# A change to a kernel

A Trainium2 kernel in raw Bass. Each change is traced through the code before it is run; then its result is given, and at the end why.

## The inputs

From the reference program:

~~~python
kernel_name = 'mk_adaln_d2_jaxref_r8_2d658a'
~~~

The reference program's inputs, by name, type and shape:

~~~text
L0_attn_x: float32 [2, 512, 256]
L0_attn_W_rvk: float32 [768, 256]
L0_attn_W_out: float32 [256, 256]
L0_attn_time_decay: float32 [256]
L0_attn_time_first: float32 [256]
L0_ffn_w_router: float32 [256, 32]
L0_ffn_corr_bias: float32 [32]
L0_ffn_gate_w: float32 [32, 256, 176]
L0_ffn_up_w: float32 [32, 256, 176]
L0_ffn_down_w: float32 [32, 176, 256]
L0_ffn_sh_gate_w: float32 [256, 352]
L0_ffn_sh_up_w: float32 [256, 352]
L0_ffn_sh_down_w: float32 [352, 256]
L0_c: float32 [2, 256]
L0_wmod: float32 [256, 1536]
L1_attn_w1: float32 [320, 256]
L1_attn_b1: float32 [320]
L1_attn_conv_w: float32 [320, 320, 4]
L1_attn_conv_b: float32 [320]
L1_attn_wa: float32 [320, 320]
L1_attn_ba: float32 [320]
L1_attn_wx: float32 [320, 320]
L1_attn_bx: float32 [320]
L1_attn_lam: float32 [320]
L1_attn_w2: float32 [256, 320]
L1_attn_b2: float32 [256]
L1_ffn_W1: float32 [1024, 256]
L1_ffn_W2: float32 [256, 1024]
L1_ffn_W3: float32 [1024, 256]
L1_c: float32 [2, 256]
L1_wmod: float32 [256, 1536]
~~~

## The kernel

This version passes the check below. Parts that the changes do not touch are left out, as marked.

~~~python
from contextlib import ExitStack
import numpy as np
import concourse.bass as bass
from concourse import mybir
F32 = mybir.dt.float32
F32R = mybir.dt.float32r
F16 = mybir.dt.float16
BF16 = mybir.dt.bfloat16
I32 = mybir.dt.int32
U32 = mybir.dt.uint32
ALU = mybir.AluOpType
ACT = mybir.ActivationFunctionType
AX = mybir.AxisListType
P = 128
B = 2
S = 512
C = 256
CT = C // P
NT = B * S // P
TB = S // P
# ... lines 21 to 24 left out
TOPK = 6
# ... lines 26 to 36 left out
R = 320
RT = 3
R_ROWS = [P, P, R - 2 * P]
TAPS = 4
PAD = 3
SW = S + 2 * PAD
CONV_K = [(i, 2 * k) for i in range(2) for k in range(TAPS)] + [(2, 0), (2, 4)]
H = 1024
HT = H // P
GATE_ORDER = ((3, 4), (0, 1, 2)), ((0, 1, 2), (3, 4))
GATE_PASSES = (0, 0, (0, 1)), (1, 0, (0, 1)), (0, 1, (0, 1)), (0, 0, (2,)), (1, 0, (2,))
EPS = 1e-5
BIG = 3.0e38
NONE = -1.0e30
START = -1.0e38
(P_TD, P_TF, P_B1, P_CB, P_BA, P_BX, P_LAM, P_C0, P_C1, P_TOK, P_J, P_ZERO) = (
    0, 2, 4, 7, 10, 13, 17, 20, 24, 28, 36, 37)
P_COLS = 40
K_ID, K_TRI, K_HAD, K_IOTA, K_THR = 0, P, 2 * P, 3 * P, 4 * P
K_COLS = 4 * P + G
SA, CA, GA, SB, CB, GB = range(6)
# ... lines 58 to 63 stand in the diff
RVK_COUNT = [{i: 3 * CT * b + RVK_ORDER[b].index((c, i)) + 1 for i in range(3)} for b in range(B) for c in range(CT)]
def two_layers(nc, x_in, small, consts, wmod0, wmod1, w_rvk, w_out, w_router, corr_bias,
               w_gu, w_dn, w_shgu, w_shdn, w_1, w_conv, w_gates, w_2, w_f13, w_f2, out):
    mod_dram = nc.dram_tensor("mod_dram", (B, 6 * C), F32, kind="Internal").ap()
    modg_dram = nc.dram_tensor("modg_dram", (B, C), F32, kind="Internal").ap()
    h2_dram = nc.dram_tensor("h2_dram", (B * S, C), F32, kind="Internal").ap()
    x1_dram = nc.dram_tensor("x1_dram", (P, NT * C), F32, kind="Internal").ap()
    y_dram = nc.dram_tensor("y_dram", ((TOPK + 1) * B * S, C), F32, kind="Internal").ap()
    with ExitStack() as ctx:
        def sb(name, shape, dt=F32):
            return ctx.enter_context(nc.sbuf_tensor(name, shape, dt))
        def sb_at(name, shape):
            at = -(-nc.sbuf_base // 32) * 32
            return sb(name, shape), at
        def rounded(name, at, *shape):
            return nc.alloc_sbuf_tensor_at(name, [P, *shape], F32R, offset=at)[(slice(None),) * (1 + len(shape))]
        def sem(name):
            return ctx.enter_context(nc.semaphore(name))
        bank = [ctx.enter_context(nc.psum_tensor(f"bank{i}", [P, 512], F32)) for i in range(8)]
# ... lines 83 to 191 left out
        YG = 4
# ... lines 193 to 199 left out
        fhw, fhl = [tiles(v[:, 0:HT * S], HT) for v in conv_mem]
        fhh = tiles(conv_mem[1][:, HT * S:2 * HT * S], HT)
# ... lines 202 to 207 left out
        X2 = take1(NT * C).rearrange("p (t c) -> p t c", t=NT)
        w2w, w2l, w2h = parts("w2", RT * C, RT)
        gatew, gatel, gateh = parts("gate", RT * 2 * R, RT)
        f2w, f2l = [tiles(v, HT) for v in take1(HT * C, "f2l")]
        f2t, f2h = [tiles(v, HT) for v in take1(HT * C, "f2h")]
# ... lines 213 to 218 left out
        yg_w = [m[0] if i < 2 else m for i, m in enumerate(yg_mem)]
        yg = [tiles(m, TOPK) for m in yg_w]
        rS, iS, aS, a2 = [tiles(m[:, 0:RT * S], RT) for m in yg_w]
# ... lines 222 to 228 left out
        tmp1 = [tile_mem[:, i * S:(i + 1) * S] for i in (2, 3)]
        w1h = rounded("w1h", tile_mem_at + 4 * 4 * S, CT, R)
        ga1 = tile_mem[:, 4 * S + CT * R:4 * S + CT * R + B * C].rearrange("p (b n) -> p b n", b=B)
        gb1 = gb0
# ... lines 233 to 246 left out
        wm1_in, w1_in, conv_in, gate_in, w2_in, f13_in, f2_in, out_out = [sem(n) for n in (
            "wm1_in", "w1_in", "conv_in", "gate_in", "w2_in", "f13_in", "f2_in", "out_out")]
        act_step, dve_step, pool_step = sem("act_step"), sem("dve_step"), sem("pool_step")
# ... lines 250 to 263 left out
            "gbraw_ready", "garaw_ready", "gacol_ready", "wt_ready", "wgT_done")]
        yT_ready = sem("yT_ready")
        proj_done = sem("proj_done")
        wg_ready, half_done = sem("wg_ready"), sem("half_done")
        x_done = sem("x_done")
        logit_done, score_ready = sem("logit_done"), sem("score_ready")
        mask_ready, rank_done = sem("mask_ready"), sem("rank_done")
        ej_ready, ejT_done, eoff_ready = sem("ej_ready"), sem("ejT_done"), sem("eoff_ready")
        onehot_ready, onehot_used = sem("onehot_ready"), sem("onehot_used")
        onehot_j_ready = sem("onehot_j_ready")
        tile_token_ready = sem("tile_token_ready")
# ... lines 275 to 280 stand in the diff
        comb_done = sem("comb_done")
        w1_done, h1_ready, conv_done = sem("w1_done"), sem("h1_ready"), sem("conv_done")
        gates_done, gates_ready, a_ready, a2_ready, mult_ready, hs_ready = [sem(n) for n in (
            "gates_done", "gates_ready", "a_ready", "a2_ready", "mult_ready", "hs_ready")]
        had_done, had_ready, f2_ready = sem("had_done"), sem("had_ready"), sem("f2_ready")
        mhalf_ready, sp_ready, pads_ready, ix_ready, a2min_ready = [sem(n) for n in (
            "mhalf_ready", "sp_ready", "pads_ready", "ix_ready", "a2min_ready")]
        hT_whole, h1_whole, hc_whole = sem("hT_whole"), sem("h1_whole"), sem("hc_whole")
        (w1_high, w1_low, conv_high, conv_low, gate_high, gate_low, w2_high, w2_low, f13_high, f13_low,
         f2_high, f2_low, hT_low, h1_low, hc_high, hc_low, hs_high, hs_low, fhid_high, fhid_low) = [sem(n) for n in (
             "w1_high", "w1_low", "conv_high", "conv_low", "gate_high", "gate_low", "w2_high", "w2_low",
             "f13_high", "f13_low", "f2_high", "f2_low", "hT_low", "h1_low", "hc_high", "hc_low",
             "hs_high", "hs_low", "fhid_high", "fhid_low")]
        ones_ready = sem("ones_ready")
        fps_done, fsil_ready, fhid_ready = sem("fps_done"), sem("fsil_ready"), sem("fhid_ready")
        def counter(eng, s):
            n = [0]
            def step(ins):
                ins.then_inc(s, 1)
                n[0] += 1
                return n[0]
            def settle(k=None):
                eng.wait_ge(s, n[0] if k is None else k)
# ... lines 304 to 309 left out
        def _(sp_):
# ... lines 311 to 333 left out
            for b in range(B):
                sp_.dma_start(gb0[:, b, :], modg_dram[b:b + 1, :].to_broadcast([P, C])).then_inc(modB_in[0], 16)
# ... lines 336 to 342 left out
            for b in range(B):
                sp_.wait_ge(x_done, b + 1)
# ... lines 345 to 357 left out
            for b in range(B):
                half = slice(b * TB * C, (b + 1) * TB * C)
                sp_.dma_start(X2.rearrange("p t c -> p (t c)")[:, half], x1_dram[:, half]).then_inc(x1_in, 16)
            def pick(t):
                src = y_dram.rearrange("(k t p) c -> t p k c", k=TOPK + 1, p=P)[t, :, 1:TOPK + 1, :]
                sp_.dma_start(yg[t % YG], src).then_inc(yg_in[t % YG], 16)
# ... lines 364 to 367 left out
            for k in range(0, HT, 4):
                sp_.dma_start(f2w[:, k:k + 4, :], w_f2[:, k:k + 4, :]).then_inc(f2_in, 16)
# ... lines 370 to 374 left out
            for b in range(B):
                src = mod_dram[b:b + 1, GA * C:(GA + 1) * C].to_broadcast([P, C])
                sp_.dma_start(ga1[:, b, :], src).then_inc(modB_in[1], 16)
            for i in range(RT):
                sp_.dma_start(gatew[:, i, :], w_gates[:, i, :]).then_inc(gate_in, 16)
            sp_.wait_ge(comb_done, NT)
            for b in range(B):
                src = mod_dram[b:b + 1, GB * C:(GB + 1) * C].to_broadcast([P, C])
                sp_.dma_start(gb1[:, b, :], src).then_inc(modB_in[1], 16)
            for k in range(CT):
# ... lines 385 to 394 stand in the diff
                for _ in range(n):
                    pe.matmul(dst, ident, ident, start=True, stop=True)
            def mod_columns(chunks):
                for n in chunks:
                    for j in range(CT * n, CT * (n + 1)):
                        for k in range(CT):
                            mm = pe.matmul(bank[COL_BANK][:, B * j:B * (j + 1)], wm0[:, k, j * P:(j + 1) * P],
                                           silc[:, B * k:B * (k + 1)], start=(k == 0), stop=(k == CT - 1))
                mm.then_inc(modT_done, 1)
            def gate_row(n):
# ... lines 405 to 423 left out
            def mod_cols(chunks, row, rows, at=5):
                pe.wait_ge(modrow_ready, rows)
                for n in chunks:
                    for h in range(CT):
                        j = CT * n + h
                        mm = pe.transpose(bank[at][:, B * j:B * (j + 1)], row[:, j * P:(j + 1) * P], ident[0:B, 0:B])
                mm.then_inc(modT_done, 1)
            def transposes(n, b, wait_free, banks=(0, 1)):
# ... lines 432 to 434 left out
                for c in range(CT):
                    for t in range(TB):
                        mm = pe.transpose(bank[banks[c]][:, t * P:(t + 1) * P], norm[:, b * TB + t, c * P:(c + 1) * P], ident)
# ... lines 438 to 444 left out
            def preload_x(b, banks):
                for t in range(TB):
                    pe.matmul(bank[banks[t // 2]][:, (t % 2) * C:(t % 2 + 1) * C], ident, X[:, b * TB + t, :],
                              start=(t % 2 == 0), stop=False, skip_group_check=True)
            def project(b, banks):
                for t in range(TB):
                    for k in range(CT):
                        mm = pe.matmul(bank[banks[t // 2]][:, (t % 2) * C:(t % 2 + 1) * C],
# ... lines 453 to 456 left out
                mm.then_inc(proj_done, 1)
# ... lines 458 to 499 left out
            for b in range(B):
                transposes(B + b, b, (x_done, b) if b else None, LN2_BANKS[b])
# ... lines 502 to 517 left out
            def shared_out(b, banks, ts):
                for t in ts:
                    for k in range(SHT):
                        mm = pe.matmul(bank[banks[t // 2]][:, (t % 2) * C:(t % 2 + 1) * C],
                                       sh_hid[0:SH_ROWS[k], k, t * P:(t + 1) * P], shdn[0:SH_ROWS[k], k, :],
                                       start=(k == 0), stop=(k == SHT - 1))
                if ts[-1] == TB - 1:
                    mm.then_inc(shy_done, 1)
            pe.wait_ge(sh_in, 32)
            pe.wait_ge(x_done, B)
# ... lines 528 to 629 left out
            for h in range(HT):
                mm = pe.matmul(bank[(6, 7, 2, 3)[h // 2]][:, (h % 2) * C:(h % 2 + 1) * C],
                               con[:, K_HAD:K_HAD + P], f2w[:, h, :], start=True, stop=True)
                if h % 2:
                    mm.then_inc(had_done, 1)
            def products(*groups):
                for i, (wi, xi) in enumerate(((0, 0), (1, 0), (0, 1))):
                    for dst, w, x, w_first, waits, done in groups:
                        for k, pair in enumerate(zip(w[wi], x[xi])):
                            for at, signal, count in waits.get(i, ()):
                                if at == k:
                                    pe.wait_ge(signal, count)
                            lhs, rhs = pair if w_first else pair[::-1]
                            mm = pe.matmul(dst, lhs, rhs, start=(i == 0 and k == 0), stop=(i == 2 and k == len(w[0]) - 1),
                                           skip_group_check=len(groups) > 1)
                        if i == 2 and done is not None:
                            mm.then_inc(done, 1)
            def both(h, l, get):
                return get(h), get(l)
            def hidden1(b):
# ... lines 650 to 653 left out
                waits = {0: [(k, hT_ready, CT * (4 + b) + k + 1) for k in range(CT)], 1: [(0, w1_low, 1)],
                         2: [(k, hT_low, CT * b + k + 1) for k in range(CT)]}
                products(*[(bank[2 + m][0:R_ROWS[m], :],
                            both(w1h, w1l, lambda v: [v[:, k, m * P:m * P + R_ROWS[m]] for k in range(CT)]),
                            both(xh, xl, lambda v: [v[:, k, :] for k in range(CT)]),
                            True, waits if m == 0 else {}, w1_done) for m in range(RT)])
            def conv(b, ms):
                pe.wait_ge(conv_high, 1)
                for m in ms:
                    if b and m == 1:
                        pe.wait_ge(gates_ready, 2 * RT)
                    waits = {0: [(k, h1_ready, RT * b + i + 1) for k, (i, o) in enumerate(CONV_K) if o == 0],
                             1: [(0, conv_low, 1)],
                             2: [(k, h1_low, RT * b + i + 1) for k, (i, o) in enumerate(CONV_K) if o == 0]}
                    products((bank[(7, 5, 6)[m]][0:R_ROWS[m], :],
                              both(convh, convl, lambda v: [v[:, k, m * P:m * P + R_ROWS[m]] for k in range(len(CONV_K))]),
                              both(h1h, h1l, lambda v: [v[i][:, o:o + S] for i, o in CONV_K]),
                              True, waits if m == ms[0] else {}, conv_done))
            def gates(b):
                pe.wait_ge(gate_high, 1)
                waits = {(0, 0): [(hc_high, RT * b + 1)], (0, 1): [(hc_high, RT * b + 2)],
# ... lines 675 to 677 left out
                for i, ms in enumerate(GATE_ORDER[b]):
                    if b == 0 and i:
                        pe.wait_ge(h1_whole, 2 * RT)
                    if b and i:
                        pe.wait_ge(hc_whole, RT * 2)
                    for p, (w, x, ks) in enumerate(GATE_PASSES):
                        for m in ms:
                            for k in ks:
                                if i == 0 and m == ms[0]:
                                    for signal, count in waits[p, k]:
                                        pe.wait_ge(signal, count)
                                mm = pe.matmul(bank[2 + m][:, :], (gateh, gatel)[w][:, k, m * P:(m + 1) * P],
                                               (hch, hcl)[x][:, k, :], start=(p == 0 and k == 0), stop=(p == 4),
# ... lines 691 to 710 stand in the diff
                    n = HT * b + pair[-1]
                    if n >= 3:
                        pe.wait_ge(fhid_ready, n - 2)
                    waits = {0: [(0, f13_high, CT)] + [(k, hT_ready, CT * (6 + b) + k + 1) for k in range(CT)],
                             1: [(0, f13_low, CT)], 2: [(k, hT_low, CT * (2 + b) + k + 1) for k in range(CT)]}
# ... lines 716 to 747 stand in the diff
            act.wait_ge(par_in, 32)
            act.activation(silc[:, :], par[:, P_C0:P_C0 + 8], ACT.Silu).then_inc(silc_ready, 1)
            step(act.activation(wneg[:, :], par[:, P_TD:P_TD + CT], ACT.Exp))
            settle()
            step(act.activation(wneg[:, :], wneg[:, :], ACT.Copy, scale=-1.0))
            def modulated(n, b, layer, sh, sc, banks=(0, 1)):
                if n in (0, 2, 4):
                    act.wait_ge(modcol_ready, n // 2 + 1)
                if layer == 1:
                    for dst, done in (([xh[:, c, :] for c in range(CT)], hT_ready),
                                      ([xw[:, c, :] for c in range(CT)], hT_whole)):
                        for c in range(CT):
                            if done is hT_ready:
                                act.wait_ge(normT_done, CT * n + c + 1)
                            act.activation(dst[c], bank[banks[c]][:, :], ACT.Identity,
# ... lines 763 to 765 left out
                for c in range(CT):
                    act.wait_ge(normT_done, CT * n + c + 1)
                    dst = hT[:, c, b * S:(b + 1) * S]
                    act.activation(dst, bank[banks[c]][:, :], ACT.Identity, bias=modcol[:, layer, CT * sh + c, b:b + 1],
# ... lines 770 to 794 left out
            def late_columns():
                act.wait_ge(modT_done, 2)
                src = bank[COL_BANK]
                w = CT * B
                act.activation(gb_raw, src[0:B, 256:256 + C], ACT.Copy).then_inc(gbraw_ready, 1)
                act.activation(gacol[:, 0, :], src[:, w * GA:w * (GA + 1)], ACT.Copy).then_inc(garaw_ready, 1)
                dst = modcol[:, 0, :, :].rearrange("p j b -> p (j b)")
                act.activation(dst[:, w * SB:w * (SB + 1)], src[:, w * SB:w * (SB + 1)], ACT.Copy)
                act.activation(dst[:, w * CB:w * (CB + 1)], src[:, w * CB:w * (CB + 1)], ACT.Identity, bias=1.0)\
# ... lines 804 to 839 left out
            for sh, sc in ((SA, CA), (SB, CB)):
                w = CT * B
                dst = modcol[:, 1, :, :].rearrange("p j b -> p (j b)")
                act.activation(dst[:, w * sh:w * (sh + 1)], bank[4][:, w * sh:w * (sh + 1)], ACT.Copy)
                ins = act.activation(dst[:, w * sc:w * (sc + 1)], bank[4][:, w * sc:w * (sc + 1)], ACT.Identity, bias=1.0)
            ins.then_inc(modcol_ready, 1)
            def keep_x(b):
# ... lines 847 to 850 left out
                ins.then_inc(x_done, 1)
# ... lines 852 to 878 left out
            def shared_copy(b, banks):
# ... lines 880 to 882 left out
                for h in range(2):
                    dst = shared_y[:, b * TB + 2 * h:b * TB + 2 * h + 2, :].rearrange("p t c -> p (t c)")
                    ins = act.activation(dst, bank[banks[h]][:, :], ACT.Copy)
# ... lines 886 to 927 left out
            for i, k in enumerate((6, 7, 2, 3)):
                act.wait_ge(had_done, i + 1)
                act.activation(f2t[:, 2 * i:2 * i + 2, :].rearrange("p h c -> p (h c)"), bank[k][:, :], ACT.Copy)\
                   .then_inc(had_ready, 1)
            def recur_hidden(b):
                if b:
                    act.wait_ge(conv_done, RT)
                for dst, done in ((h1h, h1_ready), (h1w, h1_whole)):
                    for m in range(RT):
# ... lines 937 to 939 left out
                        places = [dst[m][0:n, PAD:PAD + S]]
                        if m == 2:
                            places.append(dst[m][64:128, PAD - 2:PAD - 2 + S])
# ... lines 943 to 955 left out
            def gate_sigmoids(b):
                if b:
                    act.wait_ge(proj_done, 3)
# ... lines 959 to 961 left out
                outs = ((rS[:, 0, :], 0, P_BA, 0), (rS[:, 1, :], 1, P_BA + 1, 0),
                        (iS[:, 0, :], 2, P_BX, 0), (iS[:, 1, :], 3, P_BX + 1, 0),
                        (rS[0:64, 2, :], 4, P_BA + 2, 0), (iS[0:64, 2, :], 4, P_BX + 2, 64))
                for dst, m, k, p0 in sorted(outs, key=lambda v: order.index(v[1])):
                    act.wait_ge(gates_done, 5 * b + order.index(m) + 1)
                    n = dst.shape[0]
                    act.activation(dst, bank[2 + m][p0:p0 + n, :], ACT.Sigmoid, bias=par[p0:p0 + n, k:k + 1])\
                       .then_inc(gates_ready, 1)
            def decays(b):
                act.wait_ge(gates_ready, 2 * RT * (b + 1))
                act.wait_ge(sp_ready, 1)
                for dst, row, done in ((a2, 5, a2_ready), (aS, 4, a_ready)):
                    for m in range(RT):
                        n = R_ROWS[m]
                        act.activation(dst[0:n, m, :], rS[0:n, m, :], ACT.Exp, scale=sp[0:n, row, m:m + 1]).then_inc(done, 1)
            def roots(b):
                act.wait_ge(a2min_ready, 2 * (b + 1))
                for v in (a2[:, 0:2, :], a2[0:64, 2, :]):
                    act.activation(v, v, ACT.Sqrt, bias=1.0, scale=-1.0).then_inc(mult_ready, 1)
            def recur_high(b):
                for m in range(RT):
                    n = R_ROWS[m]
                    act.wait_ge(hs_ready, RT * b + m + 1)
                    act.activation(hsh[0:n, m, :], iS[0:n, m, :], ACT.Copy).then_inc(hs_high, 1)
            def ffn_high(b, h):
                n = HT * b + h
                act.wait_ge(fhid_ready, n + 1)
                act.activation(fhh[:, h, :], fhw[:, h, :], ACT.Copy).then_inc(fhid_high, 1)
            def ffn_silu(b, extra=None):
                for h in range(HT):
                    n = HT * b + h
                    act.wait_ge(fps_done, 2 * n + 1)
                    if n >= 2:
                        act.wait_ge(fhid_ready, n - 1)
                    act.activation(fsil[n % 2], bank[2 + 2 * (n % 3)][:, :], ACT.Silu).then_inc(fsil_ready, 1)
                    if b and h == 1:
                        act.wait_ge(proj_done, 5)
                    if h:
                        ffn_high(b, h - 1)
                    if extra:
                        extra(h)
                ffn_high(b, HT - 1)
# ... lines 1004 to 1008 left out
            conv_out(0)
            modulated(5, 1, 1, SA, CA)
            recur_hidden(1)
            for k in range(CT):
                weight_high(f13h[:, k, :], f13w[:, k, :], (f13_in, 16 * 2 * CT), f13_high)
            gate_sigmoids(0)
            decays(0)
            roots(0)
            recur_high(0)
            conv_out(1)
# ... lines 1019 to 1025 stand in the diff
        def _(pool):
            step, settle = counter(pool, pool_step)
            def inverse_root(n):
                ts = slice((n % B) * TB, (n % B + 1) * TB)
                pool.wait_ge(ve_ready, n + 1)
                if n == 0:
                    pool.wait_ge(mhalf_ready, 1)
                pool.tensor_tensor(rstd[:, ts], ve[:, ts], mhalf[:, ts], ALU.pow).then_inc(rstd_ready, 1)
            for n in range(B):
                inverse_root(n)
            for n in range(B, 2 * B):
# ... lines 1037 to 1071 left out
            for v in h1l + h1h:
                for cols in (slice(0, PAD), slice(PAD - 2 + S, SW)):
                    ins = pool.tensor_copy(v[:, cols], zero.to_broadcast([P, cols.stop - cols.start]))
# ... lines 1075 to 1079 left out
        def _(dve):
# ... lines 1081 to 1096 left out
            step(ts_(didx[:, :], didx[:, :], par[:, P_J:P_J + 1], None, ALU.add))
            def mod_cols(layer, pairs, n):
                dve.wait_ge(modT_done, n + 1)
                for sh, sc in pairs:
                    w = CT * B
                    dst = modcol[:, layer, :, :].rearrange("p j b -> p (j b)")
                    dve.tensor_copy(dst[:, w * sh:w * (sh + 1)], bank[5][:, w * sh:w * (sh + 1)])
                    ins = ts_(dst[:, w * sc:w * (sc + 1)], bank[5][:, w * sc:w * (sc + 1)], 1.0, None, ALU.add)
                ins.then_inc(modcol_ready, 1)
            def gate_floor(g, sign, size, done=None):
                step(stt(size, g, -1.0, g, ALU.mult, ALU.max))
                settle()
                ts_(sign, g, 0.0, 2.0, ALU.is_ge, ALU.mult)
                step(ts_(size, size, 0.25, None, ALU.max))
                settle()
                if done is None:
                    return step(stt(g, sign, -1.0, size, ALU.add, ALU.mult))
                stt(size, sign, -1.0, size, ALU.add, ALU.mult).then_inc(done, 1)
            def norm_stats(t, src):
                step(dve.bn_stats(out=stats[:, t, :], in_=src(t)))
# ... lines 1117 to 1121 left out
            def x2(t):
                return X2[:, t, :]
            def sum_stats(b):
                for t in range(TB):
                    if t % 2 == 0:
                        dve.wait_ge((half_done, proj_done)[t // 2], b + 1)
                    norm_stats(b * TB + t, x_sum)
            def variance(n, src, stats_done=False):
                b = n % B
                tiles = range(b * TB, (b + 1) * TB)
                if not stats_done:
                    for t in tiles:
                        norm_stats(t, src)
# ... lines 1135 to 1138 left out
                ts_(ve[:, b * TB:(b + 1) * TB], mv[:, b * TB:(b + 1) * TB, 1], EPS, None, ALU.add).then_inc(ve_ready, 1)
            def normalise(n, src):
# ... lines 1141 to 1143 left out
                for t in range((n % B) * TB, (n % B + 1) * TB):
                    ins = ts_(norm[:, t, :], src(t), mv[:, t, 0:1], rstd[:, t:t + 1], ALU.subtract, ALU.mult)
                ins.then_inc(norm_ready, 1)
            def layer_norm(n, src, stats_done=False):
                variance(n, src, stats_done)
                normalise(n, src)
            def residual(x, b, gate, done, free, tmp, banks=(0, 1)):
                dve.wait_ge(proj_done, done)
                g = gate.unsqueeze(1).to_broadcast([P, 2, C])
                for h in range(2):
                    step(tt(tmp[h].rearrange("p (t c) -> p t c", t=2),
                            bank[banks[h]][:, :].rearrange("p (t c) -> p t c", t=2), g, ALU.mult))
                settle()
                for h in range(2):
                    v = x[:, b * TB + 2 * h:b * TB + 2 * h + 2, :]
                    ins = tt(v, v, tmp[h].rearrange("p (t c) -> p t c", t=2), ALU.add)
                ins.then_inc(x_done, 1)
                dve.wait_ge(x_done, free)
            def exponents(u):
# ... lines 1163 to 1169 left out
                step(dve.tensor_tensor_scan(O[:, 1:S + 1], wneg[:, c:c + 1].to_broadcast([P, S]), k, START,
                                            ALU.add, ALU.max))
# ... lines 1172 to 1174 left out
                stt(mz[u % 2], k, par[:, P_TF + c:P_TF + c + 1], O[:, 0:S], ALU.add, ALU.subtract)\
                    .then_inc(exparg_ready, 1)
            def sums(u):
# ... lines 1178 to 1181 left out
                weighted = step(tt(Bv, a2_, v, ALU.mult))
                step(dve.tensor_tensor_scan(Q[:, 1:S + 1], a1, a2_, 0.0, ALU.mult, ALU.add))
                settle(weighted)
                step(dve.tensor_tensor_scan(PP[:, 1:S + 1], a1, Bv, 0.0, ALU.mult, ALU.add))
                dve.wait_ge(exp_ready, 4 * u + 4)
                settle()
                step(tt(a2_, r, PP[:, 0:S], ALU.mult))
                step(tt(r, r, Q[:, 0:S], ALU.mult))
                settle()
                tt(r, r, m, ALU.add).then_inc(den_ready, 1)
                tt(m, m, v, ALU.mult).then_inc(v_used, 1)
                dve.wait_ge(v_used, u + 1)
                step(tt(a2_, a2_, m, ALU.add))
            def outputs(u):
# ... lines 1196 to 1198 left out
                step(tt(r, r, inv, ALU.mult))
                settle()
                step(stt(inv, r, -2.0, inv, ALU.add, ALU.mult))
                dve.wait_ge(sig_ready, u + 1)
                step(tt(num, num, sig[u % 2], ALU.mult))
                settle()
                dve.wait_ge(rvk_done, 3 * CT * (b + 1))
                stt(hT[:, c, b * S:(b + 1) * S], num, -1.0, inv, ALU.mult, ALU.mult).then_inc(yT_ready, 1)
# ... lines 1207 to 1230 left out
            def choose(b):
                dve.wait_ge(score_ready, b + 1)
                ts = slice(b * TB, (b + 1) * TB)
                step(tt(sfc[:, ts, :], scores[:, ts, :], cbias[:, :].unsqueeze(1).to_broadcast([P, TB, E]), ALU.add))
                settle()
                f4 = sfc[:, ts, :].rearrange("p t (g a b) -> p (t g a) b", g=G, a=2)
                fl = lambda v: v[:, ts].rearrange("p t g a -> p (t g a)")
# ... lines 1238 to 1240 left out
                tt(m1[:, ts], hi2[:, ts, :, 0], hi2[:, ts, :, 1], ALU.max)
                tt(m2[:, ts], hi2[:, ts, :, 0], hi2[:, ts, :, 1], ALU.min)
                step(tt(m3[:, ts], lo2[:, ts, :, 0], lo2[:, ts, :, 1], ALU.max))
                settle()
                step(tt(m2[:, ts], m2[:, ts], m3[:, ts], ALU.max))
                settle()
                step(tt(gsx[:, ts, 0:G], m1[:, ts], m2[:, ts], ALU.add))
# ... lines 1248 to 1255 left out
                step(ts_(gmask[:, ts], grep[:, ts, 0:G], -0.5 * BIG, None, ALU.is_lt))
                settle()
                step(ts_(gpen[:, ts], gmask[:, ts], -1.0, -NONE, ALU.add, ALU.mult))
                f3 = sfc[:, ts, :].rearrange("p t (g a) -> p t g a", g=G)
                bc = lambda v: v[:, ts].unsqueeze(3).to_broadcast([P, TB, G, EG])
                x3 = sfx[:, ts, 0:E].rearrange("p t (g a) -> p t g a", g=G)
                step(tt(x3, f3, bc(gmask), ALU.mult))
                settle()
                step(tt(x3, x3, bc(gpen), ALU.add))
# ... lines 1265 to 1271 left out
                step(ts_(mask[:, ts, :], srep[:, ts, 0:E], -0.5 * BIG, None, ALU.is_lt))
                settle()
                dve.tensor_copy(mask16[:, ts, :], mask[:, ts, :]).then_inc(mask_ready, 1)
# ... lines 1275 to 1280 left out
            def shared_hidden(b, ms):
                for m in ms:
# ... lines 1283 to 1286 left out
                    tt(sh_hid[0:k, m, :], sh_sil[0:k, :], bank[3 + 2 * m][0:k, :], ALU.mult).then_inc(shhid_ready, 1)
# ... lines 1288 to 1290 left out
            step(tt(cmp8[:, :, :], bank[1][:, 0:E].unsqueeze(2).to_broadcast([P, E, G]),
                    con[:, K_THR:K_THR + G].unsqueeze(1).to_broadcast([P, E, G]), ALU.is_gt))
            settle()
            step(dve.tensor_reduce(ntile[:, :], cmp8[:, :, :], AX.X, ALU.add))
            settle()
            step(dve.tensor_tensor_scan(incl[:, :], onesE[:, :], ntile[:, :], 0.0, ALU.mult, ALU.add))
            settle()
            step(ts_(last_quad[:, :], incl[0:1, E - 1:E], -1.0, None, ALU.add))
# ... lines 1299 to 1302 left out
            step(ts_(base[:, :], base[:, :], float(P), 1.0, ALU.mult, ALU.add))
            dve.tensor_reduce(ej[:, :], ejcmp[:, :], AX.X, ALU.add).then_inc(ej_ready, 1)
            settle()
            shared_hidden(0, range(1, 2))
            step(tt(pos[:, :, :], bank[0][:, 0:NT * E].rearrange("p (t e) -> p t e", t=NT),
                    base[:, :].unsqueeze(1).to_broadcast([P, NT, E]), ALU.add))
            settle()
            step(tt(pos[:, :, :], pos[:, :, :], mask[:, :, :], ALU.mult))
# ... lines 1311 to 1314 left out
            step(ts_(pidx[:, :, :], ptop[:, :, :], -1.0, 0.0, ALU.add, ALU.max))
# ... lines 1316 to 1321 left out
            def onehots_j(t):
# ... lines 1323 to 1325 left out
                tt(onehot_j[:, t % TB * TOPK:(t % TB + 1) * TOPK, :],
                   iota16[:, 0:SLOT_TILES + 1].unsqueeze(1).to_broadcast(shape),
                   pflt[:, 0, t, 0:TOPK].unsqueeze(2).to_broadcast(shape), ALU.is_equal).then_inc(onehot_j_ready, 1)
# ... lines 1329 to 1333 left out
            for t in range(NT):
                if t + 2 < NT:
                    onehots_j(t + 2)
                for k in range(TOPK):
                    if n >= OS:
                        dve.wait_ge(onehot_used, n - OS + 1)
                    ts_(onehot_s[:, n % OS, :], iota16[:, :], pflt[:, 1, t, k:k + 1], float(2 ** k), ALU.is_equal, ALU.mult)\
# ... lines 1341 to 1353 left out
            def tile_hidden(q, r):
                dve.wait_ge(sil_ready, 4 * q + (r + 1))
                tt(hid[r % 2], sil[r % 2], bank[2 + r % 2][:, M:2 * M], ALU.mult).then_inc(hid_ready, 1)
# ... lines 1357 to 1391 left out
            def choice_weights(ks):
                eq, eqs = srep[:, :, 0:E], sfx[:, :, 0:E]
                for k in ks:
                    step(tt(eq, pos[:, :, :], ptop[:, :, k:k + 1].to_broadcast([P, NT, E]), ALU.is_equal))
                    settle()
                    step(tt(eqs, eq, scores[:, :, :], ALU.mult))
                    settle()
                    step(dve.tensor_reduce(wk[:, :, k], eqs, AX.X, ALU.add))
# ... lines 1400 to 1404 left out
            def decay_rates():
                dve.wait_ge(act_step, 6)
                step(tt(sp[:, 3, :], sp[:, 3, :], sp[:, 1, :], ALU.add))
                settle()
                ts_(sp[:, 4, :], sp[:, 3, :], -8.0, None, ALU.mult)
                ts_(sp[:, 5, :], sp[:, 3, :], -16.0, None, ALU.mult).then_inc(sp_ready, 1)
            def combine(*ts):
                dve.wait_ge(shy_ready, ts[-1] // TB + 1)
                for k in range(TOPK):
                    for t in ts:
# ... lines 1415 to 1417 left out
                        last = step(stt(acc, yg[t % YG][:, k, :], wk[:, t, k:k + 1], acc, ALU.mult, ALU.add))
                        settle(last - len(ts) + 1)
                for t in ts:
                    last = step(tt(shared_y[:, t, :], shared_y[:, t, :], gb0[:, t // TB, :], ALU.mult))
                    settle(last - len(ts) + 1)
                for t in ts:
                    settle(last - len(ts) + 1 + ts.index(t))
                    tt(X2[:, t, :], X2[:, t, :], shared_y[:, t, :], ALU.add).then_inc(comb_done, 1)
                dve.wait_ge(comb_done, ts[-1] + 1)
            def gated_input(b):
                dve.wait_ge(a2_ready, RT * (b + 1))
                for v in (a2[:, 0:2, :], a2[0:64, 2, :]):
                    ts_(v, v, 1.0, None, ALU.min).then_inc(a2min_ready, 1)
                dve.wait_ge(gates_ready, 2 * RT * (b + 1))
                for rows, ms in ((P, slice(0, 2)), (64, slice(2, 3))):
# ... lines 1433 to 1462 stand in the diff
                settle()
            def input_low(n):
                for c in range(CT):
                    dve.wait_ge(hT_whole, CT * (n - 4) + c + 1)
                    low_part(xl[:, c, :], xw[:, c, :], xh[:, c, :]).then_inc(hT_low, 1)
            def modulated1(n, b, sh, sc):
                for dst, done in ((xh, hT_ready), (xw, hT_whole)):
                    for c in range(CT):
                        dve.wait_ge(normT_done, CT * n + c + 1)
                        ts_(dst[:, c, :], bank[c][:, :], modcol[:, 1, CT * sc + c, b:b + 1],
                            modcol[:, 1, CT * sh + c, b:b + 1], ALU.mult, ALU.add).then_inc(done, 1)
            def hidden_low(b):
                for m in range(RT):
                    dve.wait_ge(h1_whole, RT * b + m + 1)
                    places = [(slice(0, R_ROWS[m]), slice(PAD, PAD + S))]
                    if m == 2:
                        places.append((slice(64, P), slice(PAD - 2, PAD - 2 + S)))
# ... lines 1480 to 1487 stand in the diff
                    low_part(dst, hc[0:n, m, :], hch[0:n, m, :]).then_inc(hc_low, 1)
            def recur_low(b):
                for m in range(RT):
                    n = R_ROWS[m]
                    dve.wait_ge(hs_high, RT * b + m + 1)
                    low_part(hsl[0:n, m, :], iS[0:n, m, :], hsh[0:n, m, :]).then_inc(hs_low, 1)
            def ffn_low(b, h):
                dve.wait_ge(fhid_high, HT * b + h + 1)
                low_part(fhl[:, h, :], fhw[:, h, :], fhh[:, h, :]).then_inc(fhid_low, 1)
            def ffn_hidden(b, extra=None):
                for h in range(HT):
                    n = HT * b + h
                    dve.wait_ge(fsil_ready, n + 1)
                    dve.wait_ge(fps_done, 2 * n + 2)
                    if b and h == 0:
                        dve.wait_ge(proj_done, 5)
                    tt(fhw[:, h, :], fsil[n % 2], bank[3 + 2 * (n % 3)][:, :], ALU.mult).then_inc(fhid_ready, 1)
# ... lines 1505 to 1508 left out
                ffn_low(b, HT - 1)
# ... lines 1510 to 1529 left out
            layer_norm(5, x2, stats_done=True)
            dve.tensor_copy(hsl[64:65, 2, :], par[64:65, P_ZERO:P_ZERO + 1].to_broadcast([1, S]))
            dve.tensor_copy(hsh[64:65, 2, :], onesE[64:65, 0:1].to_broadcast([1, S])).then_inc(ones_ready, 1)
            weight_low(gatel, gatew, gateh, (gate_high, 1), gate_low)
            conv_low_part(0)
            input_low(5)
            hidden_low(1)
            weight_low(w2l, w2w, w2h, (w2_high, 1), w2_low)
            gate_floor1(ga1, 16 * B)
            for k in range(CT):
                weight_low(f13l[:, k, :], f13w[:, k, :], f13h[:, k, :], (f13_high, k + 1), f13_low)
# ... lines 1541 to 1568 stand in the diff
    return q + (r + d) // 4, (r + d) % 4
def _cols(a, rows=P):
    n = -(-a.shape[0] // rows) * rows
    padded = np.zeros((n,) + a.shape[1:], a.dtype)
    padded[:a.shape[0]] = a
    return np.ascontiguousarray(np.moveaxis(padded.reshape((n // rows, rows) + a.shape[1:]), 0, 1))
def _flat(a):
    return np.ascontiguousarray(a.reshape(a.shape[0], -1))
def _hadamard(n):
    h = np.ones((1, 1), np.float32)
    while h.shape[0] < n:
        h = np.block([[h, h], [h, -h]])
    return h
def _lay_out(i):
# ... lines 1583 to 1606 left out
    conv = np.concatenate([taps[:, :2].reshape(P, 2 * TAPS, R),
# ... lines 1608 to 1612 left out
    return {
# ... lines 1614 to 1623 left out
        "w_conv": conv,
# ... lines 1625 to 1638 left out
~~~

## The check

Each version is built for the chip and then run in the instruction-level simulator with its race detector on. The run must end, and the outputs must be finite and agree with the reference within bounds. A version can fail by a data race, a semaphore race, a deadlock, NaN or inf, wrong values, a read of memory that it has not written, or a refusal by the build. The simulator fills memory that was never written with NaN and refuses most reads of bytes that still belong to an earlier tile.

## Change 1, to the kernel above

~~~diff
--- before.py
+++ after.py
@@ -58,6 +58,8 @@
 MOD_BANKS = 0, 1, 4
 COL_BANK = 5
 RES_BANKS = (0, 1), (2, 3)
+LAST_PIECES = range(2), range(2, 3), range(3, 4)
+OUT_BANKS = (6, 7)
 LN2_BANKS = (5, 7), (0, 1)
 ROW_BANKS = (5, 7), (0, 1)
 RVK_ORDER = [[(c, i) for i in order for c in range(CT)] for order in ((0, 1, 2), (0, 2, 1))]
@@ -275,6 +277,7 @@
         gidx_ready, didx_ready = sem("gidx_ready"), sem("didx_ready")
         shps_done, shsil_ready, shhid_ready = sem("shps_done"), sem("shsil_ready"), sem("shhid_ready")
         shy_done, shy_ready = sem("shy_done"), sem("shy_ready")
+        last_done, last_ready = sem("last_done"), sem("last_ready")
         tx_done, xgT_ready, gu_done, sil_ready, hid_ready, th_done, hidT_ready, dn_done, y_ready = [
             sem(n) for n in ("tx_done", "xgT_ready", "gu_done", "sil_ready", "hid_ready", "th_done",
                              "hidT_ready", "dn_done", "y_ready")]
@@ -385,10 +388,13 @@
                 for h in range(2):
                     sp_.dma_start(f13w[:, k, h * H:(h + 1) * H], w_f13[:, k, h * H:(h + 1) * H]).then_inc(f13_in, 16)
             ov = out.rearrange("(t p) c -> p t c", p=P)
-            for b in range(B):
-                sp_.wait_ge(x_done, 2 * B + b + 1)
-                sp_.dma_start(ov[:, b * TB:(b + 1) * TB, :], X2[:, b * TB:(b + 1) * TB, :]).then_inc(out_out, 16)
-            sp_.wait_ge(out_out, 16 * B)
+            sp_.wait_ge(x_done, 2 * B + 1)
+            sp_.dma_start(ov[:, 0:TB, :], X2[:, 0:TB, :]).then_inc(out_out, 16)
+            for i, ts in enumerate(LAST_PIECES):
+                sp_.wait_ge(last_ready, i + 1)
+                part = slice(TB + ts[0], TB + ts[-1] + 1)
+                sp_.dma_start(ov[:, part, :], X2[:, part, :]).then_inc(out_out, 16)
+            sp_.wait_ge(out_out, 16 * (1 + len(LAST_PIECES)))
         @block.tensor
         def _(pe):
             def keep_busy(n, dst):
@@ -691,20 +697,20 @@
                                                skip_group_check=True)
                             if p == 4:
                                 mm.then_inc(gates_done, 1)
-            def project3(data, w, free, waits, ts=range(TB)):
+            def project3(data, w, free, waits, ts=range(TB), banks=(0, 1), pieces=None):
                 if free:
                     pe.wait_ge(*free)
                 for t in ts:
-                    products((bank[t // 2][:, (t % 2) * C:(t % 2 + 1) * C], w, data(t), False,
-                              waits if t == ts[0] else {}, proj_done if t == TB - 1 else None))
-            def recur_out(b, free):
+                    products((bank[banks[t // 2]][:, (t % 2) * C:(t % 2 + 1) * C], w, data(t), False,
+                              waits if t == ts[0] else {}, pieces or (proj_done if t == TB - 1 else None)))
+            def recur_out(b, free, banks=(0, 1)):
                 pe.wait_ge(ones_ready, 1)
                 pe.wait_ge(w2_high, 1)
                 rows = (P, P, R_ROWS[2] + 1)
                 project3(lambda t: both(hsh, hsl, lambda v: [v[0:rows[k], k, t * P:(t + 1) * P] for k in range(RT)]),
                          both(w2h, w2l, lambda v: [v[0:rows[k], k, :] for k in range(RT)]), free,
                          {0: [(k, hs_high, RT * b + k + 1) for k in range(RT)], 1: [(0, w2_low, 1)],
-                          2: [(k, hs_low, RT * b + k + 1) for k in range(RT)]})
+                          2: [(k, hs_low, RT * b + k + 1) for k in range(RT)]}, banks=banks)
             def ffn_in(b, hs_):
                 x = both(xh, xl, lambda v: [v[:, k, :] for k in range(CT)])
                 for pair in [(h,) for h in hs_] if hs_[0] else [(0, 1)] + [(h,) for h in hs_[2:]]:
@@ -716,32 +722,31 @@
                     products(*[(bank[2 + 2 * ((HT * b + h) % 3) + up][:, :],
                                 both(f13h, f13l, lambda v: [v[:, k, up * H + h * P:up * H + (h + 1) * P] for k in range(CT)]),
                                 x, True, waits if h == 0 and up == 0 else {}, fps_done) for h in pair for up in range(2)])
-            def ffn_out(b, free, ts):
+            def ffn_out(b, free, ts, pieces=None):
                 waits = {0: [(0, f2_high, 1)] + [(k, fhid_high, HT * b + k + 1) for k in range(HT)],
                          1: [(0, f2_low, 1)], 2: [(k, fhid_low, HT * b + k + 1) for k in range(HT)]}
                 project3(lambda t: both(fhh, fhl, lambda v: [v[:, k, t * P:(t + 1) * P] for k in range(HT)]),
-                         both(f2h, f2l, lambda v: [v[:, k, :] for k in range(HT)]), free, waits if ts[0] == 0 else {}, ts)
+                         both(f2h, f2l, lambda v: [v[:, k, :] for k in range(HT)]), free, waits if ts[0] == 0 else {}, ts, pieces=pieces)
             transposes(4, 0, (shy_ready, 2))
             hidden1(0)
             conv(0, range(RT))
             transposes(5, 1, (hT_whole, CT))
             hidden1(1)
             gates(0)
-            conv(1, range(2))
+            conv(1, range(RT))
             recur_out(0, (hT_whole, CT * 2))
-            conv(1, range(2, RT))
             gates(1)
             transposes(6, 0, (x_done, 3))
             pe.wait_ge(gates_ready, 2 * RT * B)
-            ffn_in(0, range(6))
-            recur_out(1, (hT_whole, CT * 3))
-            ffn_in(0, range(6, HT))
-            ffn_out(0, (x_done, 4), range(2))
+            ffn_in(0, range(HT))
+            recur_out(1, (fhid_ready, 6), OUT_BANKS)
+            ffn_out(0, (hT_whole, CT * 3), range(2))
             transposes(7, 1, (fhid_ready, HT), (4, 5))
             ffn_out(0, None, range(2, TB))
             pe.wait_ge(hT_whole, CT * 4)
+            pe.wait_ge(x_done, 4)
             ffn_in(1, range(HT))
-            ffn_out(1, (x_done, 5), range(TB))
+            ffn_out(1, (x_done, 5), range(TB), last_done)
         @block.scalar
         def _(act):
             step, settle = counter(act, act_step)
@@ -1019,7 +1024,7 @@
             weight_high(f2h, f2w, (f2_ready, 1), f2_high)
             gate_sigmoids(1)
             decays(1)
-            ffn_silu(0, lambda h: h == 1 and roots(1) or h == 3 and recur_high(1))
+            ffn_silu(0, lambda h: h == 2 and roots(1) or h == 4 and recur_high(1))
             modulated(7, 1, 1, SB, CB, (4, 5))
             ffn_silu(1)
         @block.gpsimd
@@ -1433,30 +1438,33 @@
                     ins = tt(iS[0:rows, ms, :], iS[0:rows, ms, :], hc[0:rows, ms, :], ALU.mult)
                 ins.then_inc(ix_ready, 1)
             def recurrence(b):
+                recurrence_inputs(b)
+                recurrence_scans(b)
+            def recurrence_inputs(b):
                 dve.wait_ge(ix_ready, b + 1)
                 dve.wait_ge(mult_ready, 2 * (b + 1))
                 for rows, ms in ((P, slice(0, 2)), (64, slice(2, 3))):
-                    last = step(tt(iS[0:rows, ms, :], iS[0:rows, ms, :], a2[0:rows, ms, :], ALU.mult))
+                    step(tt(iS[0:rows, ms, :], iS[0:rows, ms, :], a2[0:rows, ms, :], ALU.mult))
+            def recurrence_scans(b):
                 settle()
                 dve.wait_ge(a_ready, RT * (b + 1))
                 for m in range(RT):
                     n = R_ROWS[m]
                     dve.tensor_tensor_scan(iS[0:n, m, :], aS[0:n, m, :], iS[0:n, m, :], 0.0, ALU.mult, ALU.add)\
                        .then_inc(hs_ready, 1)
-            def hadamard_adds():
+            def hadamard_adds(*ws):
                 dve.wait_ge(had_ready, 4)
-                src, dst = f2t, f2w
-                for w in (1, 2, 4):
+                for w in ws:
+                    src, dst = (f2w, f2t) if w == 2 else (f2t, f2w)
+                    settle()
                     s5 = src.rearrange("p (i a j) c -> p i a (j c)", a=2, j=w)
                     d5 = dst.rearrange("p (i a j) c -> p i a (j c)", a=2, j=w)
                     ins = [tt(d5[:, :, 0, :], s5[:, :, 0, :], s5[:, :, 1, :], ALU.add),
                            tt(d5[:, :, 1, :], s5[:, :, 0, :], s5[:, :, 1, :], ALU.subtract)]
                     if w < 4:
                         step(ins[1])
-                        settle()
                     else:
                         ins[1].then_inc(f2_ready, 1)
-                    src, dst = dst, src
             def gate_floor1(v, loaded):
                 dve.wait_ge(modB_in[1], loaded)
                 gate_floor(v.rearrange("p b n -> p (b n)"), *tmp1)
@@ -1480,8 +1488,8 @@
                     for rows, cols in places:
                         ins = low_part(h1l[m][rows, cols], h1w[m][rows, cols], h1h[m][rows, cols])
                     ins.then_inc(h1_low, 1)
-            def conv_low_part(b):
-                for m in range(RT):
+            def conv_low_part(b, ms=range(RT)):
+                for m in ms:
                     n = R_ROWS[m]
                     dve.wait_ge(hc_whole, RT * b + m + 1)
                     dst = hcl[:, m, :] if m < 2 else hch[64:P, m, :]
@@ -1541,28 +1549,41 @@
             gated_input(0)
             recurrence(0)
             recur_low(0)
-            hadamard_adds()
+            hadamard_adds(1)
+            conv_low_part(1, range(2))
+            hadamard_adds(2)
+            conv_low_part(1, range(2, RT))
+            hadamard_adds(4)
             residual(X2, 0, ga1[:, 0, :], 3, 3, tmp1)
             layer_norm(6, x2)
-            conv_low_part(1)
             weight_low(f2l, f2w, f2h, (f2_high, 1), f2_low)
             modulated1(6, 0, SB, CB)
             input_low(6)
             gated_input(1)
             def other_sequence(h):
-                if h == 1:
-                    recurrence(1)
+                if h == 2:
+                    recurrence_inputs(1)
                 if h == 3:
+                    recurrence_scans(1)
+                if h == 4:
                     recur_low(1)
-                if h == 5:
-                    residual(X2, 1, ga1[:, 1, :], 4, 4, tmp1)
             ffn_hidden(0, other_sequence)
+            residual(X2, 1, ga1[:, 1, :], 4, 4, tmp1, OUT_BANKS)
             layer_norm(7, x2)
             gate_floor1(gb1, 32 * B)
             residual(X2, 0, gb1[:, 0, :], 5, 5, tmp1)
             input_low(7)
             ffn_hidden(1)
-            residual(X2, 1, gb1[:, 1, :], 6, 6, tmp1)
+            for ts in LAST_PIECES:
+                n, w = len(ts), len(ts) * C
+                at = (ts[0] % 2) * C
+                g = gb1[:, 1, :].unsqueeze(1).to_broadcast([P, n, C])
+                v = tmp1[ts[0] // 2][:, at:at + w].rearrange("p (t c) -> p t c", t=n)
+                x = X2[:, TB + ts[0]:TB + ts[-1] + 1, :]
+                dve.wait_ge(last_done, ts[-1] + 1)
+                step(tt(v, bank[ts[0] // 2][:, at:at + w].rearrange("p (t c) -> p t c", t=n), g, ALU.mult))
+                settle()
+                tt(x, x, v, ALU.add).then_inc(last_ready, 1)
 def early(q, r, n):
     return isinstance(q, int) and 4 * q + r < n
 def near(q, r, d):
~~~

### Trace

1. The hunks in order.
 - Constants: `LAST_PIECES` = (0,1), (2), (3) and `OUT_BANKS` = (6, 7).
 - Semaphores `last_done` and `last_ready`.
 - SP: one output DMA for b=0, three for b=1; final wait of 16*4 on `out_out`.
 - `project3`, `recur_out`, `ffn_out`: parameters `banks` and `pieces`.
 - PE order: `conv(1)` whole before `recur_out(0)`; `ffn_in(0)` whole, then `recur_out(1)` into banks 6 and 7; new wait `x_done` 4; `ffn_out(1)` signals `last_done`.
 - ACT: `roots(1)` at h=2, `recur_high(1)` at h=4.
 - DVE: `recurrence` split in two, `hadamard_adds` per w, `conv_low_part(1)` moved earlier, residual of b=1 after `ffn_hidden(0)` from banks 6 and 7, last residual in three pieces.

2. Does `conv(1, range(RT))` overwrite live banks? It writes 7, 5, 6. `gates(0)` writes `bank[2 + m]`, so banks 5 and 6 for m=3,4. At m=1, `pe.wait_ge(gates_ready, 2 * RT)` waits for 6, and the m=2 matmuls into bank 6 follow it. Bank 7's earlier reader, `conv_out(0)`, precedes `recur_hidden(1)` on ACT, which gives the `h1_ready` counts 4 to 6 awaited in pass 0 of m=0. The removed second call took its `waits` at m=2; those counts are now awaited at m=0.

3. Can moving `conv_low_part(1)` forward on DVE deadlock? It needs `hc_whole` 4 to 6 from `conv_out(1)` on ACT, after `recur_high(0)`, which needs `hs_ready` 3 from `recurrence(0)`, earlier on DVE. `conv_out(1)` needs `conv_done`, and PE now issues all of `conv(1)` before `recur_out(0)`. No cycle shows. `gates(0)` reads `hcl` before `conv(1)` on PE, so the new write of `hcl` comes after those reads. The body of `conv_out` is left out.

4. Hadamard: w=1 goes f2t to f2w, w=2 f2w to f2t, w=4 f2t to f2w, the same chain as before. Each call begins with `settle()`, which waits for the preceding `step(ins[1])`; Vector completes in queue order. `f2_ready` rises at w=4, ahead of ACT's `weight_high(f2h, ...)`.

5. `ffn_silu` against `ffn_hidden` for b=0. At h=2 ACT runs `roots(1)`, needing `a2min_ready` 4 from `gated_input(1)`, which precedes `ffn_hidden(0)`. DVE at h=2 waits for `mult_ready` 4. At h=3 DVE scans, with `a_ready` 6 from `decays(1)`, and the `settle()` in `recurrence_scans` covers both `step` products. At h=4 ACT waits for `hs_ready` 4 to 6, and DVE then waits for `hs_high` 4 to 6. ACT at h=4 needs `fhid_ready` no higher than 4, which DVE gives at h=3. The place of `extra` in DVE's loop is in left-out lines; the chain closes when it follows the multiply.

6. Does `recur_out(1, (fhid_ready, 6), OUT_BANKS)` hit a live bank? Hidden tile n uses banks 2+2*(n%3) and the next: n=2 and n=5 use 6,7; n=6 uses 2,3; n=7 uses 4,5. `fhid_ready` 6 means the product of n=5 has read bank 7, after `fsil_ready` 6 for bank 6. Its `hs_low` counts arise at DVE h=4. Next user of 6,7 is n=8 in `ffn_in(1)`, behind `pe.wait_ge(x_done, 4)`, which the residual from `OUT_BANKS` raises. n=9 waits for `fhid_ready` 7, which frees 2,3. These hold.

7. `proj_done` counts: `recur_out(0)` gives 3, `recur_out(1)` 4, and t=3 of `ffn_out(0)` 5. `ffn_out(0)` waits `(hT_whole, CT * 3)` = 6, so `modulated1(6)` has read banks 0 and 1. `transposes(7)` into 4,5 waits for `fhid_ready` 8; its norm comes after residual 4, which needs only `proj_done` 4, already issued. No deadlock.

8. SP: `x_done` reaches 5 with the b=0 residual, and `last_ready` 1, 2, 3 admit tiles 4-5, 6, 7. The four DMAs total 64 on `out_out`, the value awaited. Slices are disjoint.

9. The last `ffn_out(1, (x_done, 5), range(TB), last_done)`. `pieces or ...` makes `done` = `last_done` for each t, so it counts 1, 2, 3, 4. Destinations are `bank[banks[t // 2]][:, (t % 2) * C:...]`: t=0,1 in bank 0 (columns 0:256, 256:512), t=2,3 in bank 1 likewise. All 128 partitions are written.

10. DVE by piece. Piece 0: wait `last_done` 2, read bank 0 columns 0:512. PE is then in bank 1, a different bank. Piece 1: wait `last_done` 3, read `bank[1][:, 0:256]`. PE meanwhile has t=3 to do, 3*HT = 24 matmuls into `bank[1][:, 256:512]`. Is there a PE wait before t=3? `free` is checked once before the t loop, and `waits` is `{}` for t != ts[0]. None exists. Does the DVE wait cover t=3? It asks for 3, not 4.

11. So PE writes bank 1 in all four quadrants while DVE reads bank 1, with no ordering. The Trainium skill's PSUM page says TensorE writing and VectorE reading one bank x quadrant at once is a `PSUM_COLLISION`, also at disjoint columns, and that guarding must be by bank and quadrant. Can timing hide it? Piece 0 is one 512-column multiply and one add, about 1.5 µs at most, while t=2 is 24 matmuls of 256 columns, about 2.6 µs. DVE is therefore probably idle when `last_done` reaches 3, and its read begins as t=3 starts. The printed code before the change read a two-tile bank only after both tiles: the old last residual waited for `proj_done` 6.

12. Remaining check: `tmp1[1]` halves 0:256 and 256:512 hold pieces 1 and 2, and `settle()` precedes each add. Operands are legal: one PSUM input and one SBUF gate.

13. Weighing: deadlock and value paths close on printed lines, but for the left-out lines that steps 3 and 5 name. One fault stands: the DVE read of bank 1 for tile 2 beside PE's writes of tile 3 into the same bank, unordered on every schedule. The forecast is a PSUM bank conflict, a data race, in the last residual.

Verdict before the run: it fails with a data race (chance of passing: 14 in 100).

### Result

The version failed with a data race.

~~~text
PsumBankConflict: PSUM bank conflict (core 0): DVE READ(bank1) and the earlier PE WRITE(bank1) both use PSUM bank 1, partitions 0-31, and nothing orders them: the earlier instruction is PE instruction #1520 and engine DVE is only synchronized with PE instructions through #1501.
Prior Instruction I-2162 :  PE Matmult out=[dt.float32@bank1_set+256:[[512, 128], [1, 256]]] in=[dt.float32r@f2h_57_set+512:[[2048, 128], [1, 256]], dt.float32r@conv_r_51_set+1408:[[8990, 128], [1, 128]]] start_tensor_calc=False stop_tensor_calc=False tile_size=(128, 128) tile_position=(0, 0) 
Current Instruction I-4789 : DVE TensorTensor wait:S[last_done]>=3 out=[dt.float32@tile_mem_set+1536:[[3264, 128], [1, 256]]] in=[dt.float32@bank1_set:[[512, 128], [1, 256]], dt.float32@gb0_set+256:[[512, 128], [1, 256]]] op=AluOpType.mult  update:S[dve_step]++1
~~~

## Trying a fix

Steps 10 and 11 found this fault: the PE write at `bank1_set+256` is tile 3, the DVE read of `bank1_set` tile 2, and `last_done` 3 covers PE only through #1501, not #1520. Giving tile 3 its own bank keeps the pieces overlapped; waiting for 4 would not.

~~~diff
--- before.py
+++ after.py
@@ -61,4 +61,5 @@
 LAST_PIECES = range(2), range(2, 3), range(3, 4)
 OUT_BANKS = (6, 7)
+LAST_BANKS = (0, 0, 1, 2)
 LN2_BANKS = (5, 7), (0, 1)
 ROW_BANKS = (5, 7), (0, 1)
@@ -702,5 +703,5 @@
                     pe.wait_ge(*free)
                 for t in ts:
-                    products((bank[banks[t // 2]][:, (t % 2) * C:(t % 2 + 1) * C], w, data(t), False,
+                    products((bank[LAST_BANKS[t] if pieces else banks[t // 2]][:, (t % 2) * C:(t % 2 + 1) * C], w, data(t), False,
                               waits if t == ts[0] else {}, pieces or (proj_done if t == TB - 1 else None)))
             def recur_out(b, free, banks=(0, 1)):
@@ -1582,5 +1583,5 @@
                 x = X2[:, TB + ts[0]:TB + ts[-1] + 1, :]
                 dve.wait_ge(last_done, ts[-1] + 1)
-                step(tt(v, bank[ts[0] // 2][:, at:at + w].rearrange("p (t c) -> p t c", t=n), g, ALU.mult))
+                step(tt(v, bank[LAST_BANKS[ts[0]]][:, at:at + w].rearrange("p (t c) -> p t c", t=n), g, ALU.mult))
                 settle()
                 tt(x, x, v, ALU.add).then_inc(last_ready, 1)
~~~

Each DVE piece now reads a bank that PE has finished. The new risk is bank 2, last used by hidden tile 15: tile 0 of `ffn_out(1)` already waits for `fhid_high` 16, which follows ACT's read of bank 2 and DVE's product. Columns stay 256:512 on both sides, and no count changes. The failure came in the last residual, so little remains for it to hide except the final output DMAs and the values. Chance of passing: 93 in 100.

The patched version passed the check.

The run confirms that tile 3's own bank removes the conflict, and it went through `ffn_out(1)` to the end; it does not show a chip's behaviour, since the patched version was not run on one. The patch cures the fault: no wait was added and all three pieces stay. Its price is a third bank, bank 2. "waiting for 4 would not" is too broad: a wait for 4 in piece 1 would order its read after tile 3 and give up only that overlap, while piece 0, on bank 0, could still overlap tiles 2 and 3.

## Why change 1 failed

The deciding rule is the one on the Trainium skill's PSUM page: engines are kept apart by bank and 32-partition quadrant, so disjoint columns of one bank are no protection. Before the change the last residual waited for `proj_done` 6, raised only after tile 3, so both tiles of bank 1 were finished.

A chip is exposed too: the page reports `PSUM_COLLISION`, status 1004, for TensorE writes overlapping VectorE reads, and wrong data for colliding readers. This kernel on a chip: not run.

The trace in hindsight. The forecast before the run was right. Steps 10 and 11 decided it, and they hold: the wait for 3 leaves out tile 3, and PE has no wait between the tiles. Recounting `h1_ready` 4 to 6, banks 6 and 7 for n=2, 5 and 8, `proj_done` 3 to 5 and `out_out` 64 finds them correct.

Step 11's timing, "its read begins as t=3 starts", was an estimate that the verdict does not need: the missing order is enough. Steps 3 and 5 leaned on left-out lines, the body of `conv_out` and the place of `extra` in DVE's loop. The patched version touches neither, so its pass speaks for both arrangements, in the simulator only.

To carry over. When a result shared by tiles in one PSUM bank is split into smaller signalled pieces, check for each piece that every TensorE write to that bank and quadrant, whatever its columns, is ordered either before the read, as by the reader's wait, or after it.
